# A change to a kernel

A Trainium2 kernel in raw Bass. Each change is traced through the code before it is run; then its result is given, and at the end why.

## The inputs

The reference program's inputs, by name, type and shape:

~~~text
x: float32 [4, 1024, 256]
ctx_1024: float32 [4, 77, 256]
mask_BxS_ff1: float32 [4, 1024]
mask_BxS2_ik0: int32 [4, 77]
L0_xattn_Ws: float32 [256, 256]
L0_xattn_W: float32 [256, 256]
L0_xattn_w: float32 [256, 1]
L0_xattn_b: float32 [1, 256]
L0_xattn_Wcw: float32 [1, 256]
L0_xattn_bcw: float32 [1]
L0_xattn_Wcb: float32 [1, 256]
L0_xattn_bcb: float32 [1]
L0_ffn_gate: float32 [256, 8]
L0_ffn_W1: float32 [8, 256, 1024]
L0_ffn_b1: float32 [8, 1024]
L0_ffn_W2: float32 [8, 1024, 256]
L0_ffn_b2: float32 [8, 256]
L0_ffn_Ws1: float32 [256, 1024]
L0_ffn_bs1: float32 [1024]
L0_ffn_Ws2: float32 [1024, 256]
L0_ffn_bs2: float32 [256]
~~~

## The kernel

This version passes the check below. Parts that the changes do not touch are left out, as marked.

~~~python
from contextlib import ExitStack
import concourse.bass as bass
from concourse import mybir
F32 = mybir.dt.float32
F32R = mybir.dt.float32r
BF16 = mybir.dt.bfloat16
I32 = mybir.dt.int32
U32 = mybir.dt.uint32
ALU = mybir.AluOpType
ACT = mybir.ActivationFunctionType
AX = mybir.AxisListType
P = 128
BANK = 512
EPS = 1e-5
NEG = 1e30
PAD = -3.0e38
CAP_FACTOR = 1.0
MIN_CAP = 8
RSQRT_MAGIC = 1597463007.0
THRESHOLD_BITS, DIGIT = 30, 2
BASE, TOP = 16512, 229344
EARLY_PAIR, LATE_SPLIT = 8, 8
FIRST_DIRECT = (4, 3, 3, 3, 2, 2, 2, 2)
AHEAD = 3
BUSY = 18
ENDS_BEHIND = 3
FFN_STEPS = ("up", "gelu", "down", "down_end", "store_out", "load_x")
PRE_EARLY = (20, 21, 22, 23, 24, 24, 25, 26, 26)
PRE_LATE = (27, 28, 30, 31, 32, 32, 33, 34, 34)
TAIL_EARLY = (-1, 0, 1, 3, 4, 5, 6, 7, 9, 9, 10, 11, 12, 11, 12, 13)
TAIL_LATE = (-1, 1, 2, 3, 6, 7, 8, 9, 12, 14, 15, 16, 17, 16, 17, 18)
TAIL_SINGLE = (-1, 0, 1, 2, 3, 4, 5, 6, 8, 8, 9, 10, 10, 10, 11, 11)
FFN = (15, 2.2)
FFN_LAST = (14, 1.7)
LAG = 2
BY_VECTOR = ("down_end", "store_out", "load_x")
B2_ROWS, B2_LOW = 64, 32
LIST_FILL = 2
PIECES = (4, 2)
SPLIT_TERMS = ((1, 0), (0, 1), (0, 0))
def tanh_blocks(B, UPB, C, T, G):
    rows = -(-T // G)
    blocks = []
    def block(units, k):
        pieces = [(r, G * k + r, c) for r in range(G) if G * k + r < T for c in range(C)]
        if not blocks:
            pieces.sort(key=lambda piece: -piece[2])
        if len(units) == 1 or len(pieces) <= G:
            blocks.append((units, k, pieces))
        else:
            for c in range(C):
                blocks.append((units, k, [p for p in pieces if p[2] == c]))
    for bb in range(B):
        pair = tuple(range(bb * UPB, (bb + 1) * UPB))
        early = EARLY_PAIR if bb == 0 else 0
        late = LATE_SPLIT if bb == B - 1 else rows
        for k in range(early):
            block(pair[:1], k)
        for k in range(early, late):
            block(pair, k)
        for unit in pair[1:]:
            for k in range(early):
                block((unit,), k)
        for unit in pair:
            for k in range(late, rows):
                block((unit,), k)
    return blocks
def direct_pieces(n, units, pieces):
    if n < len(FIRST_DIRECT):
        return FIRST_DIRECT[n]
    if len(units) > 1:
        return 1 if n % 4 == 0 and len(pieces) > 2 else 0
    return n % 2
def work_order(blocks, B, UPB, C, M, J, E, A, XB, NH, NT):
    UNITS = B * UPB
    LAST = len(blocks)
    va, vb = UNITS - 2, UNITS - 1
    passes = len(SPLIT_TERMS) * C
    order, slots = [], {}
    starts = [min(n for n in range(LAST) if UPB * bb in blocks[n][0]) for bb in range(B)]
    ends_at = {v: max(n for n in range(LAST) if v in blocks[n][0]) for v in range(UNITS)}
    def at_slots(base, places, stages):
        for place, steps in zip(places, stages, strict=True):
            slots.setdefault(base + place, []).extend(steps)
    def pre(v):
        return [[("x_stats", v)], [("x_scale", v)], [("x_norm", v)], [("x_turn", v, c) for c in range(C)],
                [("x_turned", v, c) for c in range(C)], *[[("project", v, co)] for co in range(C)],
                *[[("feat", v, co)] for co in range(C)]]
    def tail(v):
        return [[("rho_out", v)], [("rho_turn", v)], [("att_shift", v)], [("att_exp", v)], [("weigh", v)],
                [("gate_in", v)], [("gates", v)], [("y_scale", v)],
                [("y_norm", v), ("store_xn2", v)], [("y_turn", v, c) for c in range(C)],
                *[[("y_turned", v, c)] for c in range(C)], [("whole", v, j) for j in range(J)], [("logits", v)],
                [("logits_out", v), ("logits_turn", v)], [("logits_shift", v)]]
    def probs_of(v):
        return [[("logits_exp", v)], [("router", v)]]
    def down_ends(v):
        steps = [("down_end", v, half) for half in range(2)]
        steps.append(("store_out", v))
        if v + XB < UNITS:
            steps.append(("load_x", v + XB))
        return steps
# ... lines 103 to 117 left out
        before = starts[bb - 1]
        at_slots(before, PRE_EARLY, pre(early))
        at_slots(before, PRE_LATE, pre(late))
        base, early, late = starts[bb], early - UPB, late - UPB
# ... lines 122 to 125 left out
    base = ends_at[va] + 1
# ... lines 127 to 131 left out
        begin, step = (starts[bb] + FFN[0], FFN[1]) if bb + 1 < B else (starts[bb] + FFN_LAST[0], FFN_LAST[1])
# ... lines 133 to 138 left out
    def add(n):
        order.append(("add", n))
# ... lines 141 to 154 left out
    filler = [[step for step in last if step[0] in FFN_STEPS], *[slots[n] for n in sorted(slots)]]
    def fill(n=1):
        for _ in range(n):
            if filler:
                order.extend(filler.pop(0))
    def late_ffn(v):
        steps = []
        for m in range(M + 1):
            if m < M:
                steps.append([("up", v, m, 0, passes), ("gelu", v, m)])
            if m > 0:
                steps += [[("down", v, m - 1, 0, J // 2)], [("down", v, m - 1, J // 2, J)]]
        return steps
    filler += late_ffn(va) + late_ffn(vb)[:ENDS_BEHIND] + [down_ends(va)] + late_ffn(vb)[ENDS_BEHIND:] + [down_ends(vb)]
    def split(name, ex, h):
        return [("split_hi", name, ex, h), ("split_lo", name, ex, h)]
# ... lines 171 to 173 left out
    def fill_chain(n):
        for _ in range(n):
            steps = filler.pop(0)
            ended.extend(step for step in steps if step[0] in BY_VECTOR)
            order.extend(step for step in steps if step[0] not in BY_VECTOR)
# ... lines 179 to 183 left out
    beside = [[("split_lo", *step[1:])] for step in first_split] + [[step] for step in end[12]]
# ... lines 185 to 189 left out
    for hf in range(NH):
        order += [("probs_turn", hf), ("probs_out", hf)]
    order += [("load_w1", 1), ("load_w2", 1)]
    for bit in range(THRESHOLD_BITS - DIGIT, -1, -DIGIT):
        order += [("count", bit), ("total", bit)]
        fill(2)
        order += [*(beside.pop(0) if beside else []), ("decide", bit)]
    order += [("masks",), ("ranks",), ("rank_total",)]
    fill(2)
    order += [("offsets",), ("ranked",)]
# ... lines 200 to 208 left out
    def turn_gathered(ex):
        return [step for c in range(C) for step in (("g_turn", ex, c), ("g_hi", ex, c), ("g_lo", ex, c))]
    def up(ex, m):
        return [("e_up", ex, m), ("e_gelu", ex, m), ("e_hi", ex, m), ("e_lo", ex, m)]
    def listing(ex, *parts):
        steps = []
        for part in parts:
            if part == "fold":
                steps += [("fold", ex), ("folded", ex), ("gather", ex)]
            elif part == "list":
                steps += [*(("list", ex, q) for q in range(4)), ("listed", ex)]
            elif part == "mark":
                steps.append(("mark", ex))
            else:
                steps.append(("mark_slots", ex, part))
        return steps if ex < E else []
    def beside_experts(ex, m):
        steps, after = [], ex + 1 < E
# ... lines 227 to 234 left out
        if after and m in at_split:
# ... lines 236 to 260 left out
def xattn_moe_kernel(nc, x, ctx_rows, ctx_mask, Ws, W, w, b, Wcw, bcw, Wcb, bcb,
                     gate, W1, b1, W2, b2, Ws1, bs1, Ws2, bs2, out, xn2_dram):
    B, S, D = x.shape
    T = ctx_rows.shape[1]
    E, _, H = W1.shape
    C = D // P
    M = H // P
    TOK = BANK
    J = TOK // P
    UPB = S // TOK
    UNITS = B * UPB
    NTOK = B * S
    NT = NTOK // P
    CAP = max(MIN_CAP, int(CAP_FACTOR * NTOK / E))
    A = CAP // P
    G = 4
    I = -(-T // G)
    R = G * I
    ZB, XB, UR = 4, 6, 4
    WIDTH = UPB * TOK
    JT = P // E
    NH = NT // JT
    HC = 4
    NL = 3
    CANDIDATES = (1 << DIGIT) - 1
    assert D % P == 0 and CAP == TOK and I <= 32 and NT % JT == 0 and NH == 2 and UNITS % 2 == 0 and P % E == 0
    with ExitStack() as ctx:
        cursor = [BASE]
        def sb(name, shape, dt=F32, at=None):
            n = 1
            for k in shape[1:]:
                n *= k
            where = cursor[0] if at is None else at
            if at is None:
                cursor[0] += -(-n * (2 if dt == BF16 else 4) // 32) * 32
            return nc.alloc_sbuf_tensor_at(name, shape, dt, offset=where)
# ... lines 297 to 304 left out
        same_expert = sb("same_expert", [P, P])
        earlier_tile = sb("earlier_tile", [P, P])
        expert_of = sb("expert_of", [P, E])
        fold = sb("fold", [P, 32])
        iota_slot = sb("iota_slot", [P, P])
        iota_a = sb("iota_a", [P, A])
        tok_part = sb("tok_part", [P, 2])
        tok_tile = sb("tok_tile", [P, NT])
        iota_slot_h = sb("iota_slot_h", [P, P], BF16)
        NV = M * E + M + 4 * C
# ... lines 315 to 331 left out
        pt = sb("pt", [P, NH * P])
        eq = sb("eq", [P, NH * P])
        gt = sb("gt", [P, NH * P])
        scan = sb("scan", [P, 2, NH * P])
        cur = sb("cur", [P, 1], I32)
        digit = sb("digit", [P, 1], I32)
        reached = sb("reached", [P, CANDIDATES], I32)
        candidate = sb("candidate", [P, CANDIDATES], I32)
        steps_of = sb("steps_of", [P, THRESHOLD_BITS // DIGIT, CANDIDATES], I32)
        turns_of = sb("turns_of", [P, THRESHOLD_BITS // DIGIT, CANDIDATES], I32)
        cnt = sb("cnt", [P, CANDIDATES])
        off = sb("off", [P, 4])
        picked = sb("picked", [P, P])
        V = 5
        pick = sb("pick", [P, NT, 32], BF16)
        vals = sb("vals", [P, NT, E, V], BF16)
        rest = scan[:, 1, :].rearrange("p (t e) -> p t e", e=E)
        b2_raw = eq[0:B2_ROWS, :]
        b2_s = sb("b2_s", [B2_ROWS, D], F32R)
        b2_row = sb("b2_row", [B2_ROWS, E + 1], F32R)
# ... lines 352 to 386 left out
        hid = sb("hid", [P, HC, TOK])
        hid_s = sb("hid_s", [P, HC, 2, TOK], F32R)
        y = sb("y", [P, 2, A, D])
        assert cursor[0] <= early_end, (cursor[0], early_end)
        xg_s = sb("xg_s", [P, 2, 2, C, TOK], F32R, at=tr_at)
        w1_s.append(sb("w1_s1", [P, 2, C, H], F32R, at=ws1_at))
        w2_s.append(sb("w2_s1", [P, 2, M, D], F32R, at=ws1_at + 2 * C * H * 4))
# ... lines 394 to 404 left out
        banks = [ctx.enter_context(nc.psum_tensor(f"bank{i}", [P, BANK], F32)) for i in range(8)]
        RHO, UP, DOWN, MISC = (0, 1), (2, 3), (4, 5), (6, 7)
        va, vb = UNITS - 2, UNITS - 1
        LIST, SLOTS = MISC
        TOTAL = RHO[0]
        tot_ps = banks[TOTAL]
        SUM = {0: (4, 5), 1: (0, 1)}
        out_rows = out.rearrange("b s d -> (b s) d")
        passes = len(SPLIT_TERMS) * C
        blocks = tanh_blocks(B, UPB, C, T, G)
        LAST = len(blocks)
        batch_end = [max(n for n in range(LAST) if blocks[n][0][0] // UPB == bb) for bb in range(B)]
        unit_end = [max(n for n in range(LAST) if v in blocks[n][0]) for v in range(UNITS)]
        order = work_order(blocks, B, UPB, C, M, J, E, A, XB, NH, NT)
        EMPTIES = {
            "vec_out": lambda: UP[0], "txt_t": lambda c: DOWN[c], "txt_bias": lambda part, co: (DOWN if part else UP)[co],
            "wide_out": lambda i: DOWN[i], "x_turned": lambda v, c: MISC[c], "x_turned_first": lambda v, c: MISC[c], "feat": lambda v, co: MISC[co],
            "rho_out": lambda v: RHO[v % 2], "att_shift": lambda v: MISC[0], "y_turned": lambda v, c: MISC[c],
            "logits_out": lambda v: MISC[0], "logits_shift": lambda v: MISC[1], "gelu": lambda v, m: UP[m % 2],
            "down_end": lambda v, half: DOWN[half], "probs_out": lambda hf: MISC[hf], "decide": lambda bit: TOTAL,
            "offsets": lambda: TOTAL, "slots": lambda: MISC[0], "listed": lambda ex: LIST,
            "folded": lambda ex: SLOTS, "g_lo": lambda ex, c: MISC[c], "e_gelu": lambda ex, m: UP[m % 2],
        }
        BY_DMA = ("load_x", "load_w1", "load_w2", "store_xn2", "store_out", "gather", "scatter")
        count, at = {}, {}
        for step in order:
# ... lines 431 to 438 left out
        done_sem = {name: ctx.enter_context(nc.semaphore(name)) for name in count}
        final = {step[:3]: step for step in order if step[0] in ("up", "down")}
        def done(*step):
            name, n = at[step]
            return done_sem[name], n
        def signal(*step):
            return done_sem[at[step][0]]
        def semaphore(name):
            return ctx.enter_context(nc.semaphore(name))
        bank_empty = [done_sem[f"bank{i}_empty"] for i in range(8)]
        loaded = {name: semaphore(f"ld_{name}") for name in
                  ["w", "ctx", "ws", "b1", "bs1", "b", "Wcw", "Wcb", "w_col", "mask", "bcw", "bcb", "gate", "ws1", "ws2", "b2", *(f"x{v}" for v in range(UNITS)),
                   *(f"{name}_{ex}" for name in ("w1", "w2") for ex in range(E))]}
        xn2_stored = [semaphore(f"xn2_stored{v}") for v in range(UNITS)]
        stored = [semaphore(f"stored{v}") for v in range(UNITS)]
        gathered = [semaphore(f"gathered{k}") for k in range(2)]
        first_gathered = [semaphore(f"first_gathered{a}") for a in range(A)]
        scattered = semaphore("scattered")
        consts = semaphore("consts")
        CONSTS, B2_CLEAR = 15, 8
        vector_link, pool_link = semaphore("vector_link"), semaphore("pool_link")
# ... lines 460 to 470 left out
        def x_rows(v):
            return x[v // UPB, (v % UPB) * TOK:(v % UPB + 1) * TOK, :].rearrange("(j p) d -> p j d", p=P)
        def bias_of(units, t, c):
            return txt_bias[:, c, units[0] // UPB * T + t:units[0] // UPB * T + t + 1]
        def feat_of(units, c):
            first = units[0] % UPB * TOK
            return feat[:, units[0] // UPB % 2, c, first:first + len(units) * TOK]
        def halves(name, ex, h):
            raw, parts = (w1_raw, w1_s[ex % 2]) if name == "w1" else (w2_raw, w2_s[ex % 2])
            n = C * H // PIECES[ex > 0]
            part = slice(h * n, (h + 1) * n)
            return (raw[:].rearrange("p a b -> p (a b)")[:, part],
                    [parts[:, i].rearrange("p a b -> p (a b)")[:, part] for i in range(2)])
        def down_of(ex, m):
            return ("e_down", ex, m) if m < M - 1 else ("e_sum", ex, A // 2 - 1)
# ... lines 486 to 536 left out
        def _(e):
# ... lines 538 to 541 left out
            def take(bank):
                if used[bank]:
                    e.wait_ge(bank_empty[bank], used[bank])
                used[bank] += 1
                return banks[bank]
            def turn_four(dst, src, c):
                for j in range(J):
                    ins = e.transpose(dst[:, j * P:(j + 1) * P], src[:, j, c * P:(c + 1) * P], ident[:])
                return ins
            for step in order:
# ... lines 552 to 647 left out
                elif kind == "logits_turn":
                    v, = args
                    e.wait_ge(*done("logits_out", v))
                    e.transpose(take(MISC[1])[:, 0:P], lg_t[:, v % 2], ident[:]).then_inc(signal(*step), 1)
                elif kind == "up":
                    v, m, first, end = args
# ... lines 654 to 663 left out
                elif kind == "down":
# ... lines 665 to 668 left out
                    if m == 0:
                        for j in range(first, end):
                            dst = take(DOWN[j // 2]) if j % 2 == 0 else banks[DOWN[j // 2]]
                            e.matmul(dst[:, j % 2 * D:(j % 2 + 1) * D], b2_row[:, E:E + 1].broadcast_to([B2_ROWS, P]), b2_s[:],
                                     start=j % 2 == 0, stop=False, skip_group_check=True)
                    e.wait_ge(*done("gelu", v, m))
                    for j in range(first, end):
                        ins = e.matmul(banks[DOWN[j // 2]][:, j % 2 * D:(j % 2 + 1) * D], u[:, m % UR, j * P:(j + 1) * P],
# ... lines 677 to 681 left out
                    e.transpose(take(MISC[hf])[:, 0:P], probs[:, hf * JT:(hf + 1) * JT, :].rearrange("p t e -> p (t e)"),
                                ident[:]).then_inc(signal(*step), 1)
                elif kind == "total":
                    bit, = args
                    e.wait_ge(*done("count", bit))
                    e.matmul(take(TOTAL)[:, 0:CANDIDATES], same_expert[:], cnt[:], start=True, stop=True).then_inc(signal(*step), 1)
                elif kind == "rank_total":
                    e.wait_ge(*done("ranks"))
                    e.wait_ge(*done("earlier"))
                    dst = take(TOTAL)
                    flat = scan[:].rearrange("p w k -> p (w k)")
                    above, equal = flat[:, NH * P - 1:NH * P], flat[:, (NH + 1) * P - 1:(NH + 1) * P]
                    e.matmul(dst[:, 0:1 + NH], earlier_tile[:], flat[:, NH * P - 1:2 * NH * P:P], start=True, stop=False)
                    e.matmul(dst[:, 1:1 + NH], same_expert[:], above.broadcast_to([P, NH]), start=False, stop=False)
                    e.matmul(dst[:, NH:NH + 1], same_expert[:], equal, start=False, stop=True).then_inc(signal(*step), 1)
                elif kind == "slots_turn":
                    e.wait_ge(*done("ranked"))
# ... lines 699 to 712 left out
                elif kind == "fold":
                    ex, = args
                    e.wait_ge(*done("listed", ex))
                    e.matmul(take(SLOTS)[:, 0:V * A], picked[:], fold[:, 0:V * A], start=True,
                             stop=True).then_inc(signal(*step), 1)
                elif kind == "g_turn":
                    ex, c = args
# ... lines 720 to 762 left out
        def _(e):
            for name, src in vec_sources:
                e.dma_start(vec_rows[col[name]:col[name] + src.shape[0], :], src).then_inc(loaded[name], 16)
            for step in order:
# ... lines 767 to 773 left out
                elif kind == "txt_t":
                    c, = args
                    e.wait_ge(*done("ctx_turn", c))
                    e.activation(txt_t[:, c, :], banks[DOWN[c]][:, 0:B * T], ACT.Copy).then_inc(signal(*step), 1)
                elif kind == "x_turned_first":
                    v, c = args
                    e.wait_ge(*done("x_turn", v, c))
                    e.activation(tr_x[:, c, :], banks[MISC[c]][:], ACT.Copy).then_inc(signal(*step), 1)
                elif kind == "tanh":
                    n, = args
# ... lines 784 to 786 left out
                    if whole < len(pieces):
# ... lines 788 to 791 left out
                        if n >= ZB:
                            e.wait_ge(*done("rho", n - ZB))
                    for i in range(whole, len(pieces)):
                        r, t, c = pieces[i]
# ... lines 796 to 809 left out
                    v, = args
                    e.wait_ge(*done("logits_shift", v))
                    e.activation(lg[:, v], lg[:, v], ACT.Exp).then_inc(signal(*step), 1)
                elif kind == "exp_again":
                    e.wait_ge(*done("warm"))
                    e.activation(spare[:, 1:2], spare[:, 0:1], ACT.Exp).then_inc(signal(*step), 1)
                elif kind == "gelu":
# ... lines 817 to 824 left out
                    e.activation(u[:, m % UR], banks[UP[m % 2]][:], ACT.Gelu_apprx_tanh,
                                 bias=vec[:, col["bs1"] + m:col["bs1"] + m + 1]).then_inc(signal(*step), 1)
                elif kind == "split_hi":
                    name, ex, h = args
# ... lines 829 to 840 left out
                elif kind == "g_hi":
# ... lines 842 to 847 left out
                    else:
                        e.wait_ge(*done("e_up", ex - 2, M - 1))
                    e.activation(xg_s[:, ex % 2, 0, c, :], banks[MISC[c]][:], ACT.Copy).then_inc(signal(*step), 1)
                elif kind == "e_gelu":
                    ex, m = args
# ... lines 853 to 875 left out
        def _(e):
            linked = 0
            def link(ins):
                nonlocal linked
                linked += 1
                ins.then_inc(pool_link, 1)
            def inverse_root(var, ve, ry, ra):
# ... lines 883 to 896 left out
                return ins
            e.memset(ident[:], 0.0).then_inc(consts, 1)
            e.wait_ge(consts, 1)
            e.affine_select(out=ident[:], in_=ident[:], compare_op=ALU.not_equal, fill=1.0, base=0, pattern=[[-1, P]],
                            channel_multiplier=1).then_inc(consts, 1)
            e.memset(ones[:], 1.0).then_inc(consts, 1)
            e.memset(spare[:], 0.0).then_inc(consts, 1)
            e.memset(row, 0.0).then_inc(consts, 1)
            e.memset(window[:], 0.0).then_inc(consts, 1)
            e.memset(gate_cols[:], 0.0).then_inc(consts, 1)
            e.memset(b2_raw, 0.0).then_inc(consts, 1)
            e.memset(pick[:], 0.0).then_inc(consts, 1)
            e.iota(iota_slot[:], [[1, P]], base=0, channel_multiplier=0,
                   allow_small_or_imprecise_dtypes=True).then_inc(consts, 1)
            e.iota(iota_a[:], [[1, A]], base=0, channel_multiplier=0,
                   allow_small_or_imprecise_dtypes=True).then_inc(consts, 1)
            e.iota(tok_part[:], [[0, 2]], base=0, channel_multiplier=1,
                   allow_small_or_imprecise_dtypes=True).then_inc(consts, 1)
            e.iota(tok_tile[:], [[1, NT]], base=0, channel_multiplier=0,
                   allow_small_or_imprecise_dtypes=True).then_inc(consts, 1)
            e.memset(cur[:], 0).then_inc(consts, 1)
            for place in range(THRESHOLD_BITS // DIGIT):
                for i in range(CANDIDATES):
                    e.memset(steps_of[:, place, i:i + 1], (i + 1) << (place * DIGIT))
                    ins = e.memset(turns_of[:, place, i:i + 1], (i + 1 ^ i) << (place * DIGIT))
            ins.then_inc(consts, 1)
            for step in order:
                kind, args = step[0], step[1:]
# ... lines 925 to 948 left out
                elif kind == "earlier":
                    e.wait_ge(*done("router_consts"))
                    e.affine_select(out=earlier_tile[:], in_=same_expert[:], compare_op=ALU.is_gt, fill=0.0, base=0,
                                    pattern=[[1, P]], channel_multiplier=-1).then_inc(signal(*step), 1)
                elif kind == "values":
                    first, end = args
# ... lines 955 to 998 left out
        def _(e):
            linked = 0
            def link(ins):
                nonlocal linked
                linked += 1
                ins.then_inc(vector_link, 1)
            def normalise(src, dst, mean, factor):
                for j in range(J):
                    ins = e.tensor_scalar(dst[:, j, :], src[:, j, :], mean[:, j:j + 1], factor[:, j:j + 1], ALU.subtract, ALU.mult)
                return ins
# ... lines 1009 to 1022 left out
            for step in order:
# ... lines 1024 to 1067 left out
                elif kind == "add":
# ... lines 1069 to 1078 left out
                    if n >= ZB:
                        e.wait_ge(*done("rho", n - ZB))
                    for i in range(len(pieces) - direct_pieces(n, units, pieces)):
                        r, t, c = pieces[i]
# ... lines 1083 to 1085 left out
                elif kind == "wide":
                    e.wait_ge(consts, 3)
                    e.wait_ge(*done("vec_out"))
                    for i, name in enumerate(("Wcw", "Wcb")):
# ... lines 1090 to 1093 left out
                    e.wait_ge(loaded["mask"], 16)
                    e.wait_ge(consts, 5)
                    e.tensor_scalar(row[:, 0, :, 0:T], mask_i.rearrange("p (b t) -> p b t", b=B), 1.0, NEG,
                                    ALU.subtract, ALU.mult)
                    if R > T:
                        e.memset(row[:, 0, :, T:R], PAD)
                elif kind == "wide_out":
                    i, = args
                    e.wait_ge(*done("wide_project", i))
                    e.tensor_copy(row[:, 1 + i, :, 0:T],
                                  banks[DOWN[i]][:, 0:B * T].rearrange("p (b t) -> p b t", b=B)).then_inc(signal(*step), 1)
                elif kind == "reps":
                    e.wait_ge(*done("wide_out", 0))
# ... lines 1107 to 1111 left out
                elif kind == "router_consts":
                    e.wait_ge(loaded["gate"], 16)
                    e.wait_ge(consts, CONSTS)
                    e.tensor_copy(gate_cols[:, :, 0:E], gate_sb[:])
                    e.tensor_copy(iota_slot_h[:], iota_slot[:])
                    link(e.tensor_reduce(expert_of[:], ident[:].rearrange("p (t e) -> p e t", e=E), AX.X, ALU.add))
                    e.tensor_reduce(fold[:], ident[:].rearrange("p (g r) -> p r g", r=32), AX.X, ALU.add)
                    e.wait_ge(vector_link, linked)
                    e.tensor_copy(same_expert[:].rearrange("p (t e) -> p t e", e=E),
                                  expert_of[:].unsqueeze(1).broadcast_to([P, JT, E])).then_inc(signal(*step), 1)
                elif kind == "split_ws1":
                    c, = args
# ... lines 1124 to 1128 left out
                elif kind == "rho_out":
                    v, = args
                    e.wait_ge(*done("rho", unit_end[v]))
                    if v > 1:
                        e.wait_ge(*done("rho_turn", v - 2))
                    e.tensor_copy(rho_sb[:, v % 2], banks[RHO[v % 2]][:]).then_inc(signal(*step), 1)
                elif kind == "att_shift":
                    v, = args
# ... lines 1137 to 1215 left out
                elif kind == "logits_out":
                    v, = args
                    e.wait_ge(*done("logits", v))
                    if v > 1:
                        e.wait_ge(*done("logits_turn", v - 2))
                    e.tensor_copy(lg_t[:, v % 2], banks[MISC[0]][:, 0:P]).then_inc(signal(*step), 1)
                elif kind == "logits_shift":
                    v, = args
# ... lines 1224 to 1240 left out
                elif kind == "down_end":
# ... lines 1242 to 1244 left out
                    xs = x_ring[:, v % XB, 2 * half:2 * half + 2, :].rearrange("p j d -> p (j d)")
                    e.tensor_tensor(xs, banks[DOWN[half]][:], xs, ALU.add).then_inc(signal(*step), 1)
                elif kind == "probs_out":
                    hf, = args
                    e.wait_ge(*done("probs_turn", hf))
                    e.tensor_copy(pt[:, hf * P:(hf + 1) * P], banks[MISC[hf]][:, 0:P]).then_inc(signal(*step), 1)
                elif kind == "count":
                    bit, = args
                    if bit == THRESHOLD_BITS - DIGIT:
                        e.wait_ge(*done("probs_out", 0))
                        e.wait_ge(*done("probs_out", NH - 1))
                        e.wait_ge(*done("earlier"))
                        asked = steps_of[:, bit // DIGIT, :]
                    else:
                        e.wait_ge(vector_link, candidates_at)
                        asked = candidate[:]
                    for i, passed in enumerate((gt[:], eq[:], scan[:, 0, :])):
                        ins = e.tensor_scalar(passed, pt[:], asked[:, i:i + 1].bitcast(F32), None, ALU.is_ge, ALU.add,
                                              accum_out=cnt[:, i:i + 1])
                    ins.then_inc(signal(*step), 1)
                elif kind == "decide":
                    bit, = args
                    e.wait_ge(*done("total", bit))
                    e.scalar_tensor_tensor(out=reached[:], in0=tot_ps[:, 0:CANDIDATES], scalar=float(CAP),
                                           in1=turns_of[:, bit // DIGIT, :], op0=ALU.is_ge, op1=ALU.mult).then_inc(signal(*step), 1)
                    e.wait_ge(*done("decide", bit))
                    e.tensor_tensor(digit[:], reached[:, 0:1], reached[:, 1:2], ALU.bitwise_xor)
                    link(e.tensor_tensor(cur[:], reached[:, 2:3], cur[:], ALU.bitwise_xor))
                    e.wait_ge(vector_link, linked)
                    link(e.tensor_tensor(cur[:], digit[:], cur[:], ALU.bitwise_xor))
                    e.wait_ge(vector_link, linked)
                    if bit:
                        link(e.tensor_tensor(candidate[:], steps_of[:, bit // DIGIT - 1, :], cur[:].broadcast_to([P, CANDIDATES]),
                                             ALU.bitwise_or))
                        candidates_at = linked
                elif kind == "masks":
                    e.tensor_scalar(gt[:], pt[:], cur[:, 0:1].bitcast(F32), None, ALU.is_gt)
                    link(e.tensor_scalar(eq[:], pt[:], cur[:, 0:1].bitcast(F32), None, ALU.is_equal))
                elif kind == "ranks":
                    e.wait_ge(*done("values", NT - 2 * J, NT))
                    e.wait_ge(vector_link, linked)
# ... lines 1286 to 1290 left out
                elif kind == "offsets":
                    e.wait_ge(*done("rank_total"))
                    e.tensor_copy(off[:, 0:3], tot_ps[:, 0:3]).then_inc(signal(*step), 1)
                elif kind == "ranked":
                    e.wait_ge(*done("offsets"))
# ... lines 1296 to 1302 left out
                    e.wait_ge(vector_link, linked)
                    e.tensor_tensor(scan[:, 0, :], scan[:, 0, :], scan[:, 1, :], ALU.add).then_inc(signal(*step), 1)
                elif kind == "slots":
                    e.wait_ge(*done("slots_turn"))
                    e.wait_ge(*done("tanh", LAST - 1))
                    e.wait_ge(*done("rho", LAST - 1))
                    e.wait_ge(xn2_stored[vb], 16)
                    e.tensor_scalar(slot_i[:], banks[MISC[0]][:, 0:NT * E], -1.0, None, ALU.add).then_inc(signal(*step), 1)
                    e.wait_ge(*done("slots"))
                    link(e.tensor_scalar(eq[:].bitcast(I32), slot_i[:], P - 1, None, ALU.bitwise_and))
# ... lines 1313 to 1385 left out
_INS = ['x', 'ctx_1024', 'mask_BxS2_ik0', 'L0_xattn_Ws', 'L0_xattn_W', 'L0_xattn_w', 'L0_xattn_b', 'L0_xattn_Wcw',
        'L0_xattn_bcw', 'L0_xattn_Wcb', 'L0_xattn_bcb', 'L0_ffn_gate', 'L0_ffn_W1', 'L0_ffn_b1', 'L0_ffn_W2',
        'L0_ffn_b2', 'L0_ffn_Ws1', 'L0_ffn_bs1', 'L0_ffn_Ws2', 'L0_ffn_bs2']
def kernel(**inputs):
# ... lines 1390 to 1394 left out
    arrays, args = {}, []
    for name in _INS:
        a = _np.ascontiguousarray(inputs[name])
        arrays[f"in_{name}_dram"] = a
        args.append(nc.dram_tensor(f"in_{name}_dram", a.shape, _mybir.dt.from_np(a.dtype), kind="ExternalInput").ap())
    shape = tuple(inputs['x'].shape)
    out = nc.dram_tensor("out_0_dram", shape, _mybir.dt.float32, kind="ExternalOutput").ap()
    xn2 = nc.dram_tensor("xn2_dram", (shape[0] * shape[1], shape[2]), _mybir.dt.float32, kind="Internal").ap()
# ... lines 1403 to 1406 left out
~~~

## The check

Each version is built for the chip and then run in the instruction-level simulator with its race detector on. The run must end, and the outputs must be finite and agree with the reference within bounds. A version can fail by a data race, a semaphore race, a deadlock, NaN or inf, wrong values, a read of memory that it has not written, or a refusal by the build. The simulator fills memory that was never written with NaN and refuses most reads of bytes that still belong to an earlier tile.

## Change 1, to the kernel above

~~~diff
--- before.py
+++ after.py
@@ -17,7 +17,9 @@
 CAP_FACTOR = 1.0
 MIN_CAP = 8
 RSQRT_MAGIC = 1597463007.0
-THRESHOLD_BITS, DIGIT = 30, 2
+HALF_BITS, DIGIT = 15, 3
+TESTS = 2 * HALF_BITS // DIGIT
+BY_DVE, BY_ACT = 4, 3
 BASE, TOP = 16512, 229344
 EARLY_PAIR, LATE_SPLIT = 8, 8
 FIRST_DIRECT = (4, 3, 3, 3, 2, 2, 2, 2)
@@ -36,6 +38,7 @@
 BY_VECTOR = ("down_end", "store_out", "load_x")
 B2_ROWS, B2_LOW = 64, 32
 LIST_FILL = 2
+TEST_FILL = (2, 2)
 PIECES = (4, 2)
 SPLIT_TERMS = ((1, 0), (0, 1), (0, 0))
 def tanh_blocks(B, UPB, C, T, G):
@@ -190,10 +193,22 @@
     for hf in range(NH):
         order += [("probs_turn", hf), ("probs_out", hf)]
     order += [("load_w1", 1), ("load_w2", 1)]
-    for bit in range(THRESHOLD_BITS - DIGIT, -1, -DIGIT):
-        order += [("count", bit), ("total", bit)]
-        fill(2)
-        order += [*(beside.pop(0) if beside else []), ("decide", bit)]
+    held = []
+    def fill_test(n):
+        for _ in range(n):
+            for step in filler.pop(0):
+                (held if step[0] == "gelu" else order).append(step)
+    order.append(("digits",))
+    for k in range(TESTS):
+        if 2 * k == TESTS:
+            order.append(("narrow",))
+        order += [("count", k), ("sign_count", k), ("total", k), *held]
+        held.clear()
+        fill_test(TEST_FILL[k % len(TEST_FILL)])
+        order += [*([("low_digits",)] if k == 0 else beside.pop(0) if beside else []), ("decide", k), ("ask", k)]
+    order += held
+    for steps in beside:
+        order += steps
     order += [("masks",), ("ranks",), ("rank_total",)]
     fill(2)
     order += [("offsets",), ("ranked",)]
@@ -283,7 +298,9 @@
     HC = 4
     NL = 3
     CANDIDATES = (1 << DIGIT) - 1
+    LOW_UNIT = 2.0 ** -(HALF_BITS + 1)
     assert D % P == 0 and CAP == TOK and I <= 32 and NT % JT == 0 and NH == 2 and UNITS % 2 == 0 and P % E == 0
+    assert CANDIDATES == BY_DVE + BY_ACT and NTOK % (2 * JT) == 0
     with ExitStack() as ctx:
         cursor = [BASE]
         def sb(name, shape, dt=F32, at=None):
@@ -306,7 +323,6 @@
         earlier_tile = sb("earlier_tile", [P, P])
         expert_of = sb("expert_of", [P, E])
         fold = sb("fold", [P, 32])
-        iota_slot = sb("iota_slot", [P, P])
         iota_a = sb("iota_a", [P, A])
         tok_part = sb("tok_part", [P, 2])
         tok_tile = sb("tok_tile", [P, NT])
@@ -333,18 +349,22 @@
         eq = sb("eq", [P, NH * P])
         gt = sb("gt", [P, NH * P])
         scan = sb("scan", [P, 2, NH * P])
-        cur = sb("cur", [P, 1], I32)
-        digit = sb("digit", [P, 1], I32)
-        reached = sb("reached", [P, CANDIDATES], I32)
-        candidate = sb("candidate", [P, CANDIDATES], I32)
-        steps_of = sb("steps_of", [P, THRESHOLD_BITS // DIGIT, CANDIDATES], I32)
-        turns_of = sb("turns_of", [P, THRESHOLD_BITS // DIGIT, CANDIDATES], I32)
+        threshold = sb("threshold", [P, 1])
+        digit = sb("digit", [P, 1])
+        reached = sb("reached", [P, CANDIDATES])
+        candidate = sb("candidate", [P, CANDIDATES])
+        offered = sb("offered", [P, CANDIDATES])
+        signs = sb("signs", [P, CANDIDATES])
+        base = sb("base", [P, CANDIDATES])
+        steps_of = sb("steps_of", [P, TESTS, CANDIDATES])
+        asks_of = sb("asks_of", [P, TESTS, CANDIDATES])
         cnt = sb("cnt", [P, CANDIDATES])
         off = sb("off", [P, 4])
         picked = sb("picked", [P, P])
         V = 5
         pick = sb("pick", [P, NT, 32], BF16)
         vals = sb("vals", [P, NT, E, V], BF16)
+        iota_slot = gt[:, 0:P]
         rest = scan[:, 1, :].rearrange("p (t e) -> p t e", e=E)
         b2_raw = eq[0:B2_ROWS, :]
         b2_s = sb("b2_s", [B2_ROWS, D], F32R)
@@ -387,6 +407,8 @@
         hid = sb("hid", [P, HC, TOK])
         hid_s = sb("hid_s", [P, HC, 2, TOK], F32R)
         y = sb("y", [P, 2, A, D])
+        hid_flat = hid[:].rearrange("p h t -> p (h t)")
+        high, remainder, within, *passed = [hid_flat[:, i * NH * P:(i + 1) * NH * P] for i in range(8)]
         assert cursor[0] <= early_end, (cursor[0], early_end)
         xg_s = sb("xg_s", [P, 2, 2, C, TOK], F32R, at=tr_at)
         w1_s.append(sb("w1_s1", [P, 2, C, H], F32R, at=ws1_at))
@@ -408,6 +430,7 @@
         LIST, SLOTS = MISC
         TOTAL = RHO[0]
         tot_ps = banks[TOTAL]
+        TOTALS = RHO
         SUM = {0: (4, 5), 1: (0, 1)}
         out_rows = out.rearrange("b s d -> (b s) d")
         passes = len(SPLIT_TERMS) * C
@@ -421,7 +444,7 @@
             "wide_out": lambda i: DOWN[i], "x_turned": lambda v, c: MISC[c], "x_turned_first": lambda v, c: MISC[c], "feat": lambda v, co: MISC[co],
             "rho_out": lambda v: RHO[v % 2], "att_shift": lambda v: MISC[0], "y_turned": lambda v, c: MISC[c],
             "logits_out": lambda v: MISC[0], "logits_shift": lambda v: MISC[1], "gelu": lambda v, m: UP[m % 2],
-            "down_end": lambda v, half: DOWN[half], "probs_out": lambda hf: MISC[hf], "decide": lambda bit: TOTAL,
+            "down_end": lambda v, half: DOWN[half], "probs_out": lambda hf: MISC[hf], "decide": lambda k: TOTALS[k % 2],
             "offsets": lambda: TOTAL, "slots": lambda: MISC[0], "listed": lambda ex: LIST,
             "folded": lambda ex: SLOTS, "g_lo": lambda ex, c: MISC[c], "e_gelu": lambda ex, m: UP[m % 2],
         }
@@ -682,9 +705,16 @@
                     e.transpose(take(MISC[hf])[:, 0:P], probs[:, hf * JT:(hf + 1) * JT, :].rearrange("p t e -> p (t e)"),
                                 ident[:]).then_inc(signal(*step), 1)
                 elif kind == "total":
-                    bit, = args
-                    e.wait_ge(*done("count", bit))
-                    e.matmul(take(TOTAL)[:, 0:CANDIDATES], same_expert[:], cnt[:], start=True, stop=True).then_inc(signal(*step), 1)
+                    k, = args
+                    if k == 0:
+                        e.wait_ge(*done("earlier"))
+                        e.matmul(take(TOTALS[0])[:, 0:CANDIDATES], same_expert[:], base[:], start=True, stop=False)
+                    e.wait_ge(*done("count", k))
+                    e.wait_ge(*done("sign_count", k))
+                    e.matmul(banks[TOTALS[k % 2]][:, 0:CANDIDATES], same_expert[:], cnt[:], start=False,
+                             stop=True).then_inc(signal(*step), 1)
+                    if k + 1 < TESTS:
+                        e.matmul(take(TOTALS[(k + 1) % 2])[:, 0:CANDIDATES], same_expert[:], base[:], start=True, stop=False)
                 elif kind == "rank_total":
                     e.wait_ge(*done("ranks"))
                     e.wait_ge(*done("earlier"))
@@ -810,6 +840,20 @@
                     v, = args
                     e.wait_ge(*done("logits_shift", v))
                     e.activation(lg[:, v], lg[:, v], ACT.Exp).then_inc(signal(*step), 1)
+                elif kind == "sign_count":
+                    k, = args
+                    if k == 0:
+                        e.wait_ge(*done("digits"))
+                        e.wait_ge(consts, CONSTS)
+                    elif 2 * k == TESTS:
+                        e.wait_ge(*done("narrow"))
+                    else:
+                        e.wait_ge(*done("ask", k - 1))
+                    asked = asks_of[:, k, :] if 2 * k % TESTS == 0 else candidate[:]
+                    for i in range(BY_DVE, CANDIDATES):
+                        ins = e.activation(passed[i - BY_DVE], high if 2 * k < TESTS else within, ACT.Sign,
+                                           bias=asked[:, i:i + 1], accum_out=cnt[:, i:i + 1])
+                    ins.then_inc(signal(*step), 1)
                 elif kind == "exp_again":
                     e.wait_ge(*done("warm"))
                     e.activation(spare[:, 1:2], spare[:, 0:1], ACT.Exp).then_inc(signal(*step), 1)
@@ -906,7 +950,7 @@
             e.memset(gate_cols[:], 0.0).then_inc(consts, 1)
             e.memset(b2_raw, 0.0).then_inc(consts, 1)
             e.memset(pick[:], 0.0).then_inc(consts, 1)
-            e.iota(iota_slot[:], [[1, P]], base=0, channel_multiplier=0,
+            e.iota(iota_slot, [[1, P]], base=0, channel_multiplier=0,
                    allow_small_or_imprecise_dtypes=True).then_inc(consts, 1)
             e.iota(iota_a[:], [[1, A]], base=0, channel_multiplier=0,
                    allow_small_or_imprecise_dtypes=True).then_inc(consts, 1)
@@ -914,11 +958,19 @@
                    allow_small_or_imprecise_dtypes=True).then_inc(consts, 1)
             e.iota(tok_tile[:], [[1, NT]], base=0, channel_multiplier=0,
                    allow_small_or_imprecise_dtypes=True).then_inc(consts, 1)
-            e.memset(cur[:], 0).then_inc(consts, 1)
-            for place in range(THRESHOLD_BITS // DIGIT):
+            e.memset(threshold[:], 0.0)
+            e.memset(signs[:, 0:BY_DVE], 1.0)
+            e.memset(signs[:, BY_DVE:CANDIDATES], -1.0)
+            e.memset(base[:, 0:BY_DVE], 0.0)
+            e.memset(base[:, BY_DVE:CANDIDATES], float((NTOK - CAP) // (P // E))).then_inc(consts, 1)
+            for k in range(TESTS):
+                unit, first_ask = (1.0, 0.0) if 2 * k < TESTS else (LOW_UNIT, LOW_UNIT if 2 * k == TESTS else 0.0)
+                size = unit * float(1 << DIGIT * (TESTS // 2 - 1 - k % (TESTS // 2)))
+                e.memset(steps_of[:, k, 0:BY_DVE], size)
+                e.memset(steps_of[:, k, BY_DVE:CANDIDATES], -size)
                 for i in range(CANDIDATES):
-                    e.memset(steps_of[:, place, i:i + 1], (i + 1) << (place * DIGIT))
-                    ins = e.memset(turns_of[:, place, i:i + 1], (i + 1 ^ i) << (place * DIGIT))
+                    ask = first_ask + (i + 1) * size
+                    ins = e.memset(asks_of[:, k, i:i + 1], ask if i < BY_DVE else unit / 2 - ask)
             ins.then_inc(consts, 1)
             for step in order:
                 kind, args = step[0], step[1:]
@@ -1113,7 +1165,7 @@
                     e.wait_ge(loaded["gate"], 16)
                     e.wait_ge(consts, CONSTS)
                     e.tensor_copy(gate_cols[:, :, 0:E], gate_sb[:])
-                    e.tensor_copy(iota_slot_h[:], iota_slot[:])
+                    e.tensor_copy(iota_slot_h[:], iota_slot)
                     link(e.tensor_reduce(expert_of[:], ident[:].rearrange("p (t e) -> p e t", e=E), AX.X, ALU.add))
                     e.tensor_reduce(fold[:], ident[:].rearrange("p (g r) -> p r g", r=32), AX.X, ALU.add)
                     e.wait_ge(vector_link, linked)
@@ -1248,38 +1300,67 @@
                     hf, = args
                     e.wait_ge(*done("probs_turn", hf))
                     e.tensor_copy(pt[:, hf * P:(hf + 1) * P], banks[MISC[hf]][:, 0:P]).then_inc(signal(*step), 1)
+                elif kind == "digits":
+                    e.wait_ge(*done("probs_out", 0))
+                    e.wait_ge(*done("probs_out", NH - 1))
+                    e.wait_ge(*done("tanh", LAST - 1))
+                    e.wait_ge(*done("rho", LAST - 1))
+                    link(e.tensor_scalar(gt[:].bitcast(I32), pt[:].bitcast(I32), HALF_BITS, None, ALU.logical_shift_right))
+                    e.wait_ge(vector_link, linked)
+                    e.tensor_copy(high, gt[:].bitcast(I32)).then_inc(signal(*step), 1)
+                elif kind == "low_digits":
+                    link(e.tensor_scalar(eq[:].bitcast(I32), pt[:].bitcast(I32), (1 << HALF_BITS) - 1, None, ALU.bitwise_and))
+                    e.wait_ge(vector_link, linked)
+                    e.tensor_scalar(remainder, eq[:].bitcast(I32), 1.0, LOW_UNIT, ALU.add, ALU.mult).then_inc(signal(*step), 1)
                 elif kind == "count":
-                    bit, = args
-                    if bit == THRESHOLD_BITS - DIGIT:
-                        e.wait_ge(*done("probs_out", 0))
-                        e.wait_ge(*done("probs_out", NH - 1))
-                        e.wait_ge(*done("earlier"))
-                        asked = steps_of[:, bit // DIGIT, :]
+                    k, = args
+                    if k == 0:
+                        e.wait_ge(*done("digits"))
+                        e.wait_ge(consts, CONSTS)
+                    elif 2 * k == TESTS:
+                        e.wait_ge(*done("narrow"))
                     else:
-                        e.wait_ge(vector_link, candidates_at)
-                        asked = candidate[:]
-                    for i, passed in enumerate((gt[:], eq[:], scan[:, 0, :])):
-                        ins = e.tensor_scalar(passed, pt[:], asked[:, i:i + 1].bitcast(F32), None, ALU.is_ge, ALU.add,
-                                              accum_out=cnt[:, i:i + 1])
-                    ins.then_inc(signal(*step), 1)
+                        e.wait_ge(*done("ask", k - 1))
+                    asked = asks_of[:, k, :] if 2 * k % TESTS == 0 else candidate[:]
+                    for i, out_of in zip(range(BY_DVE), (gt[:], pt[:] if k else scan[:, 0, :], scan[:, 0, :] if k else passed[3], passed[4])):
+                        ins = e.tensor_scalar(out_of, high if 2 * k < TESTS else within, asked[:, i:i + 1], None, ALU.is_ge,
+                                              ALU.add, accum_out=cnt[:, i:i + 1])
+                    ins.then_inc(signal(*step), 1)
+                    if 2 * (k + 1) % TESTS:
+                        e.wait_ge(vector_link, linked)
+                        link(e.scalar_tensor_tensor(out=offered[:], in0=signs[:], scalar=threshold[:, 0:1], in1=asks_of[:, k + 1, :],
+                                                    op0=ALU.mult, op1=ALU.add))
                 elif kind == "decide":
-                    bit, = args
-                    e.wait_ge(*done("total", bit))
-                    e.scalar_tensor_tensor(out=reached[:], in0=tot_ps[:, 0:CANDIDATES], scalar=float(CAP),
-                                           in1=turns_of[:, bit // DIGIT, :], op0=ALU.is_ge, op1=ALU.mult).then_inc(signal(*step), 1)
-                    e.wait_ge(*done("decide", bit))
-                    e.tensor_tensor(digit[:], reached[:, 0:1], reached[:, 1:2], ALU.bitwise_xor)
-                    link(e.tensor_tensor(cur[:], reached[:, 2:3], cur[:], ALU.bitwise_xor))
-                    e.wait_ge(vector_link, linked)
-                    link(e.tensor_tensor(cur[:], digit[:], cur[:], ALU.bitwise_xor))
-                    e.wait_ge(vector_link, linked)
-                    if bit:
-                        link(e.tensor_tensor(candidate[:], steps_of[:, bit // DIGIT - 1, :], cur[:].broadcast_to([P, CANDIDATES]),
-                                             ALU.bitwise_or))
-                        candidates_at = linked
+                    k, = args
+                    e.wait_ge(*done("total", k))
+                    e.tensor_scalar(reached[:], banks[TOTALS[k % 2]][:, 0:CANDIDATES], float(CAP), None, ALU.is_ge, ALU.add,
+                                    accum_out=digit[:, 0:1]).then_inc(signal(*step), 1)
+                elif kind == "ask":
+                    k, = args
+                    e.wait_ge(*done("decide", k))
+                    if 2 * (k + 1) % TESTS:
+                        e.wait_ge(vector_link, linked)
+                        e.scalar_tensor_tensor(out=candidate[:], in0=steps_of[:, k, :], scalar=digit[:, 0:1], in1=offered[:],
+                                               op0=ALU.mult, op1=ALU.add).then_inc(signal(*step), 1)
+                        link(e.scalar_tensor_tensor(out=threshold[:], in0=steps_of[:, k, 0:1], scalar=digit[:, 0:1],
+                                                    in1=threshold[:], op0=ALU.mult, op1=ALU.add))
+                    else:
+                        e.scalar_tensor_tensor(out=threshold[:], in0=steps_of[:, k, 0:1], scalar=digit[:, 0:1], in1=threshold[:],
+                                               op0=ALU.mult, op1=ALU.add).then_inc(signal(*step), 1)
+                elif kind == "narrow":
+                    e.wait_ge(*done("ask", TESTS // 2 - 1))
+                    e.wait_ge(*done("low_digits"))
+                    link(e.scalar_tensor_tensor(out=remainder, in0=high, scalar=threshold[:, 0:1], in1=remainder, op0=ALU.is_equal,
+                                                op1=ALU.mult))
+                    e.wait_ge(vector_link, linked)
+                    link(e.scalar_tensor_tensor(out=within, in0=high, scalar=threshold[:, 0:1], in1=remainder, op0=ALU.is_gt,
+                                                op1=ALU.max))
+                    e.wait_ge(vector_link, linked)
+                    e.memset(threshold[:], LOW_UNIT).then_inc(signal(*step), 1)
                 elif kind == "masks":
-                    e.tensor_scalar(gt[:], pt[:], cur[:, 0:1].bitcast(F32), None, ALU.is_gt)
-                    link(e.tensor_scalar(eq[:], pt[:], cur[:, 0:1].bitcast(F32), None, ALU.is_equal))
+                    e.wait_ge(*done("ask", TESTS - 1))
+                    e.tensor_scalar(gt[:], within, threshold[:, 0:1], None, ALU.is_gt)
+                    link(e.tensor_scalar(eq[:], within, threshold[:, 0:1], None, ALU.is_equal))
                 elif kind == "ranks":
                     e.wait_ge(*done("values", NT - 2 * J, NT))
                     e.wait_ge(vector_link, linked)
~~~

### Trace

1. Hunks in order.
- Constants: `HALF_BITS, DIGIT = 15, 3`, `TESTS` = 10, `BY_DVE, BY_ACT = 4, 3`, `TEST_FILL = (2, 2)`.
- Order: ten tests with `digits`, `sign_count`, `low_digits`, `ask`, `narrow`. `gelu` steps are held back, and leftover `beside` entries are appended.
- `LOW_UNIT` = 2^-16 and a new assert.
- Memory: `iota_slot` becomes `gt[:, 0:P]`. Float `threshold`, `digit`, `reached`, `candidate`, `offered`, `signs`, `base`, `steps_of`, `asks_of`. Eight slices of `hid`.
- PSUM: `TOTALS = RHO`, banks 0 and 1. `decide` empties `TOTALS[k % 2]`.
- TensorE: `base` matmul, then the `cnt` matmul.
- ScalarE: `sign_count`. GpSimd: constants. VectorE: the search.

2. Does the `consts` count still reach 15? The increments are ident 1, select 2, ones 3, spare 4, row 5, window 6, gate_cols 7, b2_raw 8, pick 9, four iotas 13, the last `base` memset 14, and the last `asks_of` memset 15. `B2_CLEAR` = 8 holds. Memsets without an increment precede the counted one, and each Q7 core handles its own partitions in order.

3. Space. Removed: 512 + 4·32 + 2·192 = 1024 bytes. Added: 7·32 + 2·288 = 800 bytes. `cnt` stays in 32 bytes. The arena shrinks.

4. Sizes. `CAP == TOK` = 512, `NH == 2` and NT = 4E give E = 8, NTOK = 4096, JT = 16. `hid` has 4·512 = 2048 elements, exactly eight slices of 256. `passed` has five: ScalarE uses 0 to 2, and VectorE uses 4, plus 3 at k = 0.

5. Is the sign count equal to the direct count? `Sign(high + 0.5 - ask)` is never zero, because `high` and the ask are integers. One expert's sum is 2N − 4096. `base` adds 16·224 = 3584, giving 2N − 512. That is at least 512 exactly when N ≥ 512, the same test as in columns 0 to 3. The identity holds.

6. Digits by hand. k = 0 has size 4096 and asks 4096 to 28672; k = 4 has size 1. Bits of a probability shifted by 15 reach 32512 at most, exact in fp32. `digit` is the number of reached candidates, 0 to 7, since they are monotone. Column 0 at the next test is `steps_of*digit + threshold + ask`. Column 4 is its negative plus unit/2, by the signs −1 and −size. Both are right.

7. Low half. `remainder` is (low+1)·2^-16, at most 0.5. `narrow` gives 1.0 above the high threshold, `remainder` on equality, and 0 below. At k = 5 the ask contains `LOW_UNIT`. From k = 6 the threshold, set by `e.memset(threshold[:], LOW_UNIT)`, supplies it once. All values are multiples of 2^-17 up to 1, exact. `masks` compares `within` with the final threshold and yields the old `gt` and `eq`.

8. PSUM at the first trips. `total` 0 takes bank 0, writes `base` with start=True, waits for both counts, accumulates, and then takes bank 1. `total` 1 accumulates in bank 1 and takes bank 0, waiting on `decide` 0, which depends only on `total` 0. At k = 9 there is no further take. Ten takes match ten `decide` steps. `rank_total` then takes bank 0 after `decide` 8, and `offsets` empties it. The `first_mm` of the prefetch clears only the other bank. While `decide` k reads bank k%2, TensorE writes the other one. No collision.

9. Is `cnt` overwritten under a matmul? `count` 1 and `sign_count` 1 wait `ask` 0, behind `decide` 0, behind `total` 0. At k = 5 both wait `narrow`, behind `ask` 4. The two engines write disjoint columns. `candidate` is rewritten in `ask` k after `decide` k, which follows `sign_count` k through `total`.

10. VectorE read-after-write. `offered` waits `vector_link` for the previous threshold; `ask` waits the link of `offered`. At k = 4 and 9 the `offered` block is absent, so who covers `threshold` from `ask` 3 and 8? `decide` 4 and 9 are later VectorE instructions, and `ask` waits their completion, so on the strict FIFO engine the earlier write is covered. `high` follows a wait on `gt`, and `remainder` one on `eq`. In `narrow` each dependent operation waits.

11. Reused scratch. `low_digits` reads `pt` during k = 0; `count` 1 overwrites `pt` later on the same engine, behind its wait on `ask` 0. `masks` no longer reads `pt`. `iota_slot` is copied in `router_consts` before `digits` writes `gt`. Any hidden use of either buffer cannot be checked.

12. Held `gelu`. The items run up m, down (m−1) in two parts, up m+1. A held `gelu` is emitted after the next `total`. `up` 0 and the first `down` 0 are two items apart, and two items make one test, so the flush always comes between them. `up` m+2 is at least four items after `up` m. Vb's first `down` precedes `down_ends(va)`, so TensorE may block there, after the last `total`. `down_end` of va waits for va's last `down`, which stands earlier on TensorE. No cycle is printed. Ten tests consume 20 items instead of 30; the later drain is partly left out.

13. Operand rules. `Sign` is given a [P,1] fp32 bias and an accumulator output, both of which ScalarE supports. The shift and the mask work on int32 views in and out. `decide` has one PSUM input. The 2-input VectorE forms start at partition 0. No illegal form is seen.

14. Is `hid` free at `digits`? It lies in the arena that ends at `early_end` and reuses early buffers. The new waits are `done("tanh", LAST - 1)` and `done("rho", LAST - 1)`. `slots` has these and also `xn2_stored[vb]`. The buffer that the store reads, and its address, are left out. If it lay under `hid`, the new writes would race with the DMA. If only the tanh buffers lie there, the two waits suffice. The printed lines do not show an overlap. ScalarE's and VectorE's later writes to `hid` are behind `digits`, and `e_gelu` is behind `masks` through the gather.

15. Weighing. The arithmetic, counts, bank alternation and reuse all close. The riskiest new access is the write of `high` into `hid`, closed on printed evidence by the tanh and rho waits in `digits`. A missing wait on the xn2 store would be a race, but it is only possible. The forecast is that the version passes.

Verdict before the run: it passes the check (chance of passing: 75 in 100).

### Result

The version passed the check.

## Why change 1 passed

A near version failed with a data race:

~~~text
RaceCondition: Single-core race (core 0)
READ(threshold_88) without proper synchronization with prior op WRITE(threshold_88) which is DVE instruction #1134, but this READ is only synchronized with DVE instructions through #1133.
Prior Instruction I-9104 : DVE TensorScalarPtr out=[dt.float32@threshold_88_set:[[1, 128], [1, 1]]] in=[dt.float32@steps_of_95_set:[[70, 128], [1, 1]], dt.float32@digit_89_set:[[1, 128], [1, 1]], dt.float32@threshold_88_set:[[1, 128], [1, 1]]] op0=AluOpType.mult reverse0=False op1=AluOpType.add reverse1=False apply_transpose=False is_tensor_scalar_addr=False is_scalar_tensor_tensor=True is_tensor_tensor_scan=False negate_second_output=False 
[cut]
~~~

From that version to this one:

~~~diff
--- before.py
+++ after.py
@@ -1328,4 +1328,5 @@
                     ins.then_inc(signal(*step), 1)
                     if 2 * (k + 1) % TESTS:
+                        e.wait_ge(vector_link, linked)
                         link(e.scalar_tensor_tensor(out=offered[:], in0=signs[:], scalar=threshold[:, 0:1], in1=asks_of[:, k + 1, :],
                                                     op0=ALU.mult, op1=ALU.add))
@@ -1342,6 +1343,6 @@
                         e.scalar_tensor_tensor(out=candidate[:], in0=steps_of[:, k, :], scalar=digit[:, 0:1], in1=offered[:],
                                                op0=ALU.mult, op1=ALU.add).then_inc(signal(*step), 1)
-                        e.scalar_tensor_tensor(out=threshold[:], in0=steps_of[:, k, 0:1], scalar=digit[:, 0:1], in1=threshold[:],
-                                               op0=ALU.mult, op1=ALU.add)
+                        link(e.scalar_tensor_tensor(out=threshold[:], in0=steps_of[:, k, 0:1], scalar=digit[:, 0:1],
+                                                    in1=threshold[:], op0=ALU.mult, op1=ALU.add))
                     else:
                         e.scalar_tensor_tensor(out=threshold[:], in0=steps_of[:, k, 0:1], scalar=digit[:, 0:1], in1=threshold[:],
~~~

The easiest place to break is `threshold`, which is written and read on VectorE. `ask` writes `candidate` with `then_inc(signal(*step), 1)`, and only afterwards updates `threshold`. So the next `count`, with `e.wait_ge(*done("ask", k - 1))`, learns that `candidate` is complete but nothing about the later `threshold` write. Its `offered` operation then reads `scalar=threshold[:, 0:1]`.

The near version had no semaphore on that write and no wait before `offered`. The message fits: the write to `threshold` is DVE instruction #1134, while the read is synchronized only through #1133, likely the `candidate` operation. The message is cut before it names the reader; the differing lines make it likely `offered`.

Here the write is wrapped in `link(...)`, and `e.wait_ge(vector_link, linked)` stands before `offered`. Both are needed.

The rule comes from the message: program order on VectorE does not synchronize a read after a write. The Trainium skill's VectorE page agrees that its DRAIN does not make such a read safe, but also reports that one intervening DVE operation removed the stale read in its measurement. Four `tensor_scalar` counts stand between here, so harm on a chip from the near version is unclear; not run.

The trace in hindsight. The forecast was right. Step 10 decided it: it says `offered` waits `vector_link` for the previous threshold, and it also covers k = 4 and k = 9, where 2·(k+1) is 10 and 20 and the `offered` block is absent. Step 15 ranked the write into `hid` as riskiest, while the near version broke on `threshold`.

The recount gives consts 15, space 1024 removed against 800 added, 2N − 4096 + 3584, and 20 filler items against 30.

Steps 11, 12 and 14 rested partly on left-out lines. The pass settles, for the simulator only, that the digits' writes into `hid` meet no unordered access and that the shortened filler does not deadlock.

To carry over. When a step signals one VectorE write and then makes a second, check that a later reader of the second waits on an increment that covers it, not only on the step's signal. Check too the trips where that wait's block is skipped.
